# A change to a kernel

A Trainium2 kernel in raw Bass. Each change is traced through the code before it is run; then its result is given, and at the end why.

## The inputs

From the reference program:

~~~python
kernel_name = 'mk_hybrid_d2_jaxref_r8_af8f7c'
~~~

The reference program's inputs, by name, type and shape:

~~~text
L0_attn_a_x: float32 [4, 1024, 128]
L0_attn_a_W_in: float32 [512, 128]
L0_attn_a_conv_w: float32 [256, 4]
L0_attn_a_conv_b: float32 [256]
L0_attn_a_W_xproj: float32 [33, 256]
L0_attn_a_A_log: float32 [16]
L0_attn_a_D_param: float32 [256]
L0_attn_a_W_out: float32 [128, 256]
L0_attn_b_qkv_weight: float32 [384, 128]
L0_attn_b_proj_weight: float32 [128, 128]
L0_attn_b_proj_bias: float32 [128]
L0_ffn_router_W: float32 [128, 15]
L0_ffn_router_b: float32 [15]
L0_ffn_sW1: float32 [128, 128]
L0_ffn_sb1: float32 [128]
L0_ffn_sW2: float32 [128, 128]
L0_ffn_sb2: float32 [128]
L0_ffn_eW1: float32 [15, 128, 128]
L0_ffn_eb1: float32 [15, 128]
L0_ffn_eW2: float32 [15, 128, 128]
L0_ffn_eb2: float32 [15, 128]
L1_attn_a_Wq: float32 [128, 128]
L1_attn_a_Wk: float32 [128, 128]
L1_attn_a_Wv: float32 [128, 128]
L1_attn_a_Wbeta: float32 [64, 128]
L1_attn_a_bbeta: float32 [64]
L1_attn_a_Wmix: float32 [64, 128]
L1_attn_a_bmix: float32 [64]
L1_attn_a_Wout: float32 [128, 128]
L1_attn_a_bout: float32 [128]
L1_attn_a_ln_g: float32 [128]
L1_attn_a_ln_b: float32 [128]
L1_attn_b_W_qkv: float32 [384, 128]
L1_attn_b_b_qkv: float32 [384]
L1_attn_b_W_o: float32 [128, 128]
L1_attn_b_b_o: float32 [128]
L1_ffn_router_W: float32 [128, 15]
L1_ffn_router_b: float32 [15]
L1_ffn_sW1: float32 [128, 128]
L1_ffn_sb1: float32 [128]
L1_ffn_sW2: float32 [128, 128]
L1_ffn_sb2: float32 [128]
L1_ffn_eW1: float32 [15, 128, 128]
L1_ffn_eb1: float32 [15, 128]
L1_ffn_eW2: float32 [15, 128, 128]
L1_ffn_eb2: float32 [15, 128]
~~~

## The kernel

This version passes the check below. Parts that the changes do not touch are left out, as marked.

~~~python
from contextlib import ExitStack
import numpy as np
import concourse.bass as bass
from concourse import mybir
P = 128
BATCH, SEQ = 4, 1024
TILES = BATCH * SEQ // P
TPB = SEQ // P
GT = 4
BLK = GT * P
BLOCKS = TILES // GT
LN_EPS = 1e-5
# ... lines 13 to 19 left out
class Chain:
    def __init__(self, eng, sem, base=0):
        self.eng, self.sem, self.base, self.n = eng, sem, base, 0
    def link(self, ins):
        self.n += 1
        ins.then_inc(self.sem, 1)
        self.eng.wait_ge(self.sem, self.base + self.n)
class Banks:
    def __init__(self, psum):
        self.psum, self.taken = psum, 0
    def take(self, *dims):
        n = int(np.prod(dims)) // BLK
        banks = self.psum[:, self.taken:self.taken + n, :].rearrange("p n k -> p (n k)")
        self.taken += n
        letters = " ".join("abcd"[:len(dims)])
        return banks.rearrange(f"p ({letters}) -> p {letters}", **dict(zip("abcd", dims)))
def wide(col, n):
    return col.unsqueeze(len(col.shape)).to_broadcast(list(col.shape) + [n])
def shape_constants():
    ident = np.eye(P, dtype=np.float32)
# ... lines 40 to 50 left out
    return {
# ... lines 52 to 57 left out
        "mamba": {
            "sum_mid": to_target - before_mid,
            "sum_rest": (same & (t[:, None] > t[None, :])).astype(np.float32),
            "sum_sel": np.concatenate([totals, totals * (t <= middle).astype(np.float32)[:, None]], axis=1),
            "chunk_mask": totals,
            "chunk_causal": to_target,
            "ones_col": np.ones((P, 1), np.float32),
        },
# ... lines 66 to 71 stand in the diff
        "soft": {
            "sel": select_parts(),
            "shift_rows": np.stack([np.zeros(P), t % 32 < 2], axis=1).astype(np.float32),
            "head_rows": (t[:, None] // 32 == np.arange(4)[None, :]).astype(np.float32),
            "causal": later * minus,
        },
    }
def select_parts():
    sel = np.zeros((P, 2, 2, P), np.float32)
# ... lines 81 to 86 left out
class Prenorm:
    def __init__(self, nc, ctx, const, x, name, xt_ps, parities=2):
        self.nc, self.const, self.x = nc, const, x
        def sb(n, shape):
            return ctx.enter_context(nc.sbuf_tensor(f"{name}_{n}", shape, F32))
        def sem(n):
            return nc.alloc_semaphore(f"{name}_{n}")
        self.stats = sb("stats", [P, GT, 6])
        self.mv = sb("mv", [P, GT, 2])
        self.rstd = sb("rstd", [P, GT])
        self.pause = sb("pause", [1, 4])
        self.xn = sb("xn", [P, GT, P])
        self.xt = sb("xt", [P, parities, BLK])
        self.xt_ps = xt_ps
        self.stat_link, self.stats_ready = sem("stat_link"), sem("stats_ready")
        self.rstd_ready, self.xn_ready = sem("rstd_ready"), sem("xn_ready")
        self.xt_ps_ready, self.xt_ready = sem("xt_ps_ready"), sem("xt_ready")
    def statistics(self, dve, q, tile=None):
        self.moments(dve, q, tile)
        self.aggregate(dve, q)
    def moments(self, dve, q, tile=None):
        tile = tile or (lambda j: q * GT + j)
        dve.wait_ge(self.xn_ready, q)
# ... lines 110 to 122 stand in the diff
        self.nc.gpsimd.tensor_tensor(self.rstd[:, :], self.mv[:, :, 1], self.const["minus_half"][:, 0:GT],
                                     ALU.pow).then_inc(self.rstd_ready, 1)
    def scale(self, dve, q, tile=None, xn_used=None, xn_free=None):
        tile = tile or (lambda j: q * GT + j)
        dve.wait_ge(self.rstd_ready, q + 1)
        dve.wait_ge(xn_free if xn_free is not None else self.xt_ps_ready, q)
        if xn_used is not None:
            dve.wait_ge(xn_used, q)
# ... lines 131 to 133 left out
        ins.then_inc(self.xn_ready, 1)
    def transpose(self, pe, q):
        pe.wait_ge(self.xn_ready, q + 1)
        pe.wait_ge(self.xt_ready, q)
        for j in range(GT):
            ins = pe.transpose(self.xt_ps[:, j, :], self.xn[:, j, :], self.const["ident"][:, :])
        ins.then_inc(self.xt_ps_ready, 1)
    def copy(self, act, q, p, xt_used=None):
        act.wait_ge(self.xt_ps_ready, q + 1)
        if xt_used is not None:
            act.wait_ge(*xt_used)
        self.nc.scalar.copy(self.xt[:, p, :], self.xt_ps[:, :, :]).then_inc(self.xt_ready, 1)
NS = 16
SW = 32
DI = 2 * P
HALVES = 2
CONV = 4
CHUNK = 32
CHUNKS = P // CHUNK
# ... lines 153 to 157 left out
STEP_ROWS = 16
def mamba_stage(nc, x, const, w, loaded, name):
    with ExitStack() as ctx:
        def sb(n, shape, dt=F32):
            return ctx.enter_context(nc.sbuf_tensor(f"{name}_{n}", shape, dt))
        def sem(n):
            return nc.alloc_semaphore(f"{name}_{n}")
# ... lines 165 to 172 left out
def mamba_scan(nc, x, const, w, loaded, name, y, gate, xc, flag, coef_dram):
    with ExitStack() as ctx:
        def sb(n, shape, dt=F32):
            return ctx.enter_context(nc.sbuf_tensor(f"{name}_{n}", shape, dt))
        def sem(n):
            return nc.alloc_semaphore(f"{name}_{n}")
        banks = Banks(const["psum"])
        tr_ps = banks.take(GT, P)
        ring_ps = banks.take(2, BATCH, P)
        small_ps = banks.take(BLK)
        g_ps = tr_ps
        y_ps = banks.take(HALVES, BATCH, P)
        u_ps = banks.take(CHUNKS, DI)
        DBL, CUM, REST, SEL = 0, 160, 288, 416
        norm = Prenorm(nc, ctx, const, x, name + "_n", parities=1, xt_ps=tr_ps)
# ... lines 188 to 218 left out
        ring_ready, ring_used = sem("ring_ready"), sem("ring_used")
# ... lines 220 to 225 left out
        hm_ready, y_ready, y_copied = sem("hm_ready"), sem("y_ready"), sem("y_copied")
        link_sem, coef_stored, verdict_ready, sum_ready, flag_ready = (
            sem("link"), sem("coef_stored"), sem("verdict_ready"), sem("sum_ready"), sem("flag_ready"))
        out_coef_ready, conv_link, prep_link = sem("out_coef_ready"), sem("conv_link"), sem("prep_link")
        block = ctx.enter_context(nc.Block())
        RING = 6
        def tiles(eng, scan):
# ... lines 233 to 260 left out
        def _(pe):
            pe.wait_ge(*loaded)
            pe.wait_ge(init_done, 1)
            def project(a, tr_free):
# ... lines 265 to 338 left out
            def project(a):
                norm.copy(act, a, 0)
                for i in range(HALVES):
                    act.wait_ge(ring_ready, RING * a + i + 1)
                    act.wait_ge(halo_done, a)
                    nc.scalar.copy(xp[:, i, :, CONV - 1:], ring_ps[:, i, :, :]).then_inc(ring_used, 1)
                for i in range(HALVES):
                    act.wait_ge(ring_ready, RING * a + 2 + i + 1)
                    nc.scalar.activation(tz[:, i, :, :], ring_ps[:, i, :, :], ACT.Tanh, scale=0.5).then_inc(tz_done, 1)
# ... lines 348 to 354 left out
            def decays(a):
                act.wait_ge(hm_ready, a)
                act.wait_ge(sums_ready, a + 1)
                nc.scalar.activation(e_pos[:, :], small_ps[:, CUM:CUM + P], ACT.Exp)
                nc.scalar.activation(e_neg[:, :], small_ps[:, CUM:CUM + P], ACT.Exp, scale=-1.0)
                nc.scalar.activation(e_rest[:, :], small_ps[:, REST:REST + P], ACT.Exp)
                nc.scalar.activation(coef[:, 2, :], la[:, :, :], ACT.Exp)
                nc.scalar.activation(sel[:, :], small_ps[:, SEL:SEL + 2 * CHUNKS], ACT.Exp).then_inc(exps_done, 1)
# ... lines 363 to 385 left out
        def _(dve):
            dve.wait_ge(*loaded)
            dve.wait_ge(init_done, 1)
            STEPS, PREP_STEPS, CONV_STEPS = 16, 16, HALVES * (CONV - 1)
# ... lines 390 to 533 left out
def mamba_steps(nc, name, y, xc, flag, coef_dram):
    with ExitStack() as ctx:
# ... lines 536 to 540 left out
        step_link = nc.alloc_semaphore(f"{name}_step_link")
# ... lines 542 to 625 left out
def ffn_stage(nc, x, const, w, loaded, name, out=None, fetch=None):
    with ExitStack() as ctx:
        def sb(n, shape, dt=F32):
            return ctx.enter_context(nc.sbuf_tensor(f"{name}_{n}", shape, dt))
        def sem(n):
            return nc.alloc_semaphore(f"{name}_{n}")
        banks = Banks(const["psum"])
        h_ps = banks.take(2, BLK)
        y_ps = banks.take(Y_BANKS, GT, P)
        norm = Prenorm(nc, ctx, const, x, name + "_n", xt_ps=banks.take(GT, P))
# ... lines 636 to 650 left out
        h_ready, relu_done, y_ready, acc_done = sem("h_ready"), sem("relu_done"), sem("y_ready"), sem("acc_done")
# ... lines 652 to 753 left out
            def copy_x(q, p):
                norm.copy(act, q, p)
                nc.scalar.copy(xt_parts[:, p, 0, :], norm.xt_ps[:, :, :]).then_inc(xt_high, 1)
# ... lines 757 to 782 left out
        def _(dve):
            STEPS = 1 + 3 + 3
# ... lines 785 to 858 left out
BPB = BLOCKS // BATCH
def linear_attention_stage(nc, x, const, w, loaded, name):
    with ExitStack() as ctx:
        def sb(n, shape, dt=F32):
            return ctx.enter_context(nc.sbuf_tensor(f"{name}_{n}", shape, dt))
        def sem(n):
            return nc.alloc_semaphore(f"{name}_{n}")
        banks = Banks(const["psum"])
        norm = Prenorm(nc, ctx, const, x, name + "_n", xt_ps=banks.take(GT, P))
# ... lines 868 to 871 left out
        y_ps = banks.take(GT, P)
        RD = P // 4
        qt = sb("qt", [P, BPB, BLK])
        kv = sb("kv", [P, GT, 2 * P + 1])
# ... lines 876 to 882 left out
        nd_ready, ratio_link, ratio_ready = sem("nd_ready"), sem("ratio_link"), sem("ratio_ready")
        rt_ps_ready, rt_ready = sem("rt_ps_ready"), sem("rt_ready")
        y_ready, x_done = sem("y_ready"), sem("x_done")
# ... lines 886 to 900 left out
        def _(pe):
# ... lines 902 to 912 left out
            def state(q):
# ... lines 914 to 967 left out
        def _(act):
            act.wait_ge(one_set, 1)
            def copy_x(q):
                norm.copy(act, q, q % BPB, (q_ready, q - 1) if q >= BPB else None)
            def features(q):
                act.wait_ge(kv_ps_ready, q + 1)
                act.wait_ge(vk_added, q)
                for half in range(2):
                    tiles = slice(half * GT // 2, (half + 1) * GT // 2)
# ... lines 977 to 1001 left out
        def _(dve):
# ... lines 1003 to 1006 left out
            def heads(b):
                dve.wait_ge(vk_added, BPB * (b + 1))
                if b:
                    dve.wait_ge(nd_ready, BPB * b)
# ... lines 1011 to 1013 left out
            def divide(q):
                dve.wait_ge(nd_ready, q + 1)
# ... lines 1016 to 1019 left out
                nc.vector.reciprocal(rden[:, :, :], rden[:, :, :]).then_inc(ratio_link, 1)
# ... lines 1021 to 1026 left out
            def add(q):
                dve.wait_ge(y_ready, q + 1)
                dve.wait_ge(bias_added, q + 1)
                xq = x[:, q * GT:(q + 1) * GT, :]
                nc.vector.tensor_tensor(xq, y_ps[:, :, :], xq, ALU.add).then_inc(x_done, 1)
# ... lines 1032 to 1035 left out
            for q in range(0, BLOCKS, BPB):
# ... lines 1037 to 1042 left out
                    normalise(q + 4)
                add(q)
                if more:
                    heads(q // BPB + 1)
                add(q + 1)
HD4 = 4
RH = P // HD4
DECAYS = 2
# ... lines 1051 to 1059 stand in the diff
            return ctx.enter_context(nc.sbuf_tensor(f"{name}_{n}", shape, dt))
        def sem(n):
# ... lines 1062 to 1121 stand in the diff
                for dst, src in fetch[0]:
                    sp.dma_start(dst, src).then_inc(fetch[1], 16)
# ... lines 1124 to 1370 stand in the diff
                ins.then_inc(z_link, 1)
                dve.wait_ge(z_link, 2 * q + 1)
                nc.vector.memset(norm.pause[:, 0:1], 0.0)
                for j in range(GT):
# ... lines 1375 to 1423 stand in the diff
PROBS = 4
VW = 32
KTS = ((0, 4), (1, 8))
E_STEPS = 2 * sum(n for _, n in KTS)
PV_STEPS = E_STEPS // 2
PV_LAG = 4
def exp_steps():
    return [(qb, kt, pair, kt == 0, kt == n - 1) for qb, n in KTS for kt in range(n) for pair in range(HT // 2)]
# ... lines 1432 to 1434 left out
        for half in range(1 + i // GT):
# ... lines 1436 to 1443 left out
def softmax_events():
    first, second = stack_events(0, 0), stack_events(0, 1)
# ... lines 1446 to 1487 left out
def softmax_stage(nc, x, const, w, loaded, name):
    with ExitStack() as ctx:
        def sb(n, shape, dt=F32):
            return ctx.enter_context(nc.sbuf_tensor(f"{name}_{n}", shape, dt))
        def sem(n):
            return nc.alloc_semaphore(f"{name}_{n}")
        banks = Banks(const["psum"])
# ... lines 1495 to 1498 left out
        norm = Prenorm(nc, ctx, const, x, name + "_n", parities=1, xt_ps=misc_ps)
        xt = norm.xt[:, 0, :]
        sel = sb("sel", [P, HT, 2, 2, P], F32R)
        ident = sb("ident", [P, P], F32R)
# ... lines 1503 to 1512 left out
        shift = sb("shift", [P, BLK])
# ... lines 1514 to 1525 left out
        ESTEPS, MJOBS = exp_steps(), max_jobs()
# ... lines 1527 to 1535 left out
        def own_rows(eng, u, p, done):
            now = slice(p * BLK, (p + 1) * BLK)
# ... lines 1538 to 1544 left out
        def run(event, step):
            for ev in START:
                event(*ev)
            for u in range(UNITS):
                for n in range(E_STEPS):
                    step(u, n)
                    for ev in UNIT_EVENTS[u][n]:
                        event(*ev)
        block = ctx.enter_context(nc.Block())
        @block.gpsimd
        def _(pool):
# ... lines 1556 to 1558 left out
            def event(kind, *at):
# ... lines 1560 to 1566 left out
                if kind == "stat":
# ... lines 1568 to 1570 left out
                    tiles = x[:, q * GT:(q + 1) * GT, :]
# ... lines 1572 to 1755 left out
        def _(dve):
# ... lines 1757 to 1759 left out
            def event(kind, *at):
# ... lines 1761 to 1783 left out
                if kind == "m":
                    u, j = at
                    i, half, width, heads = MJOBS[j]
# ... lines 1787 to 1815 left out
                if kind == "y":
# ... lines 1817 to 1820 left out
                    xq = x[:, q * GT:(q + 1) * GT, :]
# ... lines 1822 to 1827 left out
def hybrid_kernel(nc, arrays, out):
    with ExitStack() as ctx:
# ... lines 1830 to 1849 left out
        const, const_copies = resident("const_")
        const["psum"] = ctx.enter_context(nc.psum_tensor("psum", [P, 8, BLK], F32))
# ... lines 1852 to 1855 left out
        first = [(x[:, :, :], arrays["x"].rearrange("b (t p) c -> p (b t) c", p=P))] + const_copies + mamba_copies
# ... lines 1857 to 1886 left out
def host_layout(a):
    def t(m):
        return np.swapaxes(m, -1, -2)
# ... lines 1890 to 1911 left out
    lin = {"q": t(qkv[:P]), "kv": t(qkv[P:]), "proj": t(a[m + "proj_weight"]), "proj_row": a[m + "proj_bias"][None]}
    m = "L1_attn_a_"
    c = np.arange(P)
    head, swapped = c // HD4, c // HD4 * HD4 + (c + HD4 // 2) % HD4
    rows = [a[m + "Wq"], a[m + "Wq"][swapped], a[m + "Wk"], a[m + "Wk"][swapped]]
    rows += [a[m + "Wv"][head * HD4 + i] for i in range(HD4)]
    rows += [a[m + "Wbeta"][head * DECAYS + i] for i in range(DECAYS)]
    ret = {
# ... lines 1920 to 1926 stand in the diff
    m = "L1_attn_b_"
    qkv, b = a[m + "W_qkv"], a[m + "b_qkv"]
    soft = {
        "qk": np.stack([t(qkv[:P]), t(qkv[P:2 * P])], axis=1), "v": t(qkv[2 * P:]),
        "qk_b": t(b[:2 * P].reshape(2, P)), "v_row": b[None, 2 * P:],
        "o": t(a[m + "W_o"]), "o_row": a[m + "b_o"][None],
    }
# ... lines 1934 to 1940 left out
def kernel(**inputs):
# ... lines 1942 to 1945 left out
    arrays = {n: nc.dram_tensor("in_" + n, v.shape, mybir.dt.from_np(v.dtype), kind="ExternalInput").ap()
# ... lines 1947 to 1951 left out
~~~

## The check

Each version is built for the chip and then run in the instruction-level simulator with its race detector on. The run must end, and the outputs must be finite and agree with the reference within bounds. A version can fail by a data race, a semaphore race, a deadlock, NaN or inf, wrong values, a read of memory that it has not written, or a refusal by the build. The simulator fills memory that was never written with NaN and refuses most reads of bytes that still belong to an earlier tile.

## Change 1, to the kernel above

~~~diff
--- before.py
+++ after.py
@@ -66,6 +66,8 @@
         "ret": {
             "head_sel": np.kron(np.eye(P // 4, dtype=np.float32), np.ones((4, 1), np.float32)),
             "half": np.full((P, 1), 0.5, np.float32),
+            "spread": ((t[:, None, None] // 32 == np.arange(4)[None, :, None])
+                       & (t[:, None, None] % 32 == t[None, None, :] % 32)).astype(np.float32),
             "cos": np.cos(angle),
             "sin": np.sin(angle) * np.where(d < 2, -1, 1).astype(np.float32)[:, None],
         },
@@ -110,13 +112,15 @@
         for j in range(GT):
             ins = self.nc.vector.bn_stats(self.stats[:, j, :], self.x[:, tile(j), :])
         ins.then_inc(self.stat_link, 1)
-    def aggregate(self, dve, q):
+    def aggregate(self, dve, q, negate=False):
         dve.wait_ge(self.stat_link, 2 * q + 1)
         self.nc.vector.memset(self.pause[:, 0:1], 0.0)
         for j in range(GT):
             ins = self.nc.vector.bn_aggr(self.mv[:, j, :], self.stats[:, j, :])
         ins.then_inc(self.stat_link, 1)
         dve.wait_ge(self.stat_link, 2 * q + 2)
+        if negate:
+            self.nc.vector.tensor_scalar(self.mv[:, :, 0], self.mv[:, :, 0], -1.0, None, ALU.mult)
         self.nc.vector.tensor_scalar_add(self.mv[:, :, 1], self.mv[:, :, 1], LN_EPS).then_inc(self.stats_ready, 1)
     def invert(self, pool, q):
         pool.wait_ge(self.stats_ready, q + 1)
@@ -1051,9 +1055,15 @@
 BETA_MIN, BETA_MAX = 0.85, 0.9995
 DEN_EPS = 1e-6
 STATES = HD4 + 1
-POOL_STATES = ((1, 2), (1,))
 W_V, W_BETA = 4, 8
-RING = 8
+JOBS = (0, 1, 2, 3, W_BETA, W_BETA + 1, W_V, W_V + 1, W_V + 2, W_V + 3)
+RING_BANKS = 3
+KEPT = 4
+def read_by_tanh(n):
+    return JOBS[n % len(JOBS)] >= W_BETA
+def readers_up_to(n):
+    tanh = sum(read_by_tanh(k) for k in range(n + 1))
+    return tanh if read_by_tanh(n) else n + 1 - tanh
 def retention_stage(nc, x, const, w, loaded, name, fetch=None):
     with ExitStack() as ctx:
         def sb(n, shape, dt=F32):
@@ -1062,60 +1072,50 @@
             return nc.alloc_semaphore(f"{name}_{n}")
         banks = Banks(const["psum"])
         norm = Prenorm(nc, ctx, const, x, name + "_n", xt_ps=banks.take(GT, P))
-        ring_ps = banks.take(2, BLK)
-        beta_ps = banks.take(BLK)
-        num_ps = banks.take(DECAYS, GT, HD4, RH)
-        den_ps = banks.take(4, GT, RH)
+        ring_ps = banks.take(RING_BANKS, BLK)
+        num_ps = banks.take(DECAYS, BLK)
+        small_ps = banks.take(4, P)
         y_ps = banks.take(GT, P)
-        mix_ps = beta_ps[:, 0:GT * RH].rearrange("p (t h) -> p t h", t=GT)
+        den_ps, mix_ps = small_ps[:, 0:DECAYS, :], small_ps[:, DECAYS, :]
         mix_w = sb("mix_w", [P, RH])
-        mix_b = sb("mix_b", [1, RH])
+        half_mix_b = sb("half_mix_b", [P, 1])
         half_b = sb("half_b", [P, DECAYS])
+        eps = sb("eps", [P, 1])
+        shift = sb("shift", [P, GT])
         rope_a = sb("rope_a", [P, 2, BLK])
         rope_b = sb("rope_b", [P, 2, BLK])
         rot = sb("rot", [P, 2, BLK])
         ex = sb("ex", [P, 2, BLK])
         th = sb("th", [P, DECAYS, BLK])
-        mix_th = sb("mix_th", [P, GT, RH])
+        mix_th = sb("mix_th", [P, P])
         phi = sb("phi", [P, 2, 2, BLK])
         kv = sb("kv", [P, 2, HD4, BLK])
         beta = sb("beta", [P, 2, DECAYS, BLK])
-        mix = sb("mix", [P, 2, DECAYS, GT, RH])
+        mix = sb("mix", [P, 2, DECAYS, P])
         state = sb("state", [P, DECAYS, STATES, BLK])
-        carry = sb("carry", [P, DECAYS, STATES])
-        rd = sb("rd", [P, DECAYS, GT, RH])
-        ym = sb("ym", [P, DECAYS, GT, HD4, RH])
-        ytok = sb("ytok", [P, GT, P])
-        yt = sb("yt", [P, BLK])
-        res = sb("res", [P, TILES, P])
+        prod = sb("prod", [P, STATES, BLK])
+        num = sb("num", [P, DECAYS, BLK])
+        rd = sb("rd", [P, DECAYS, P])
+        ym = sb("ym", [P, DECAYS, BLK])
+        res = sb("res", [P, KEPT, GT, P])
         z = sb("z", [P, GT, P])
         zn = sb("zn", [P, GT, P])
         z_stats = sb("z_stats", [P, GT, 6])
         z_mv = sb("z_mv", [P, GT, 2])
         z_rstd = sb("z_rstd", [P, GT])
-        weights_ready, res_ready = sem("weights_ready"), sem("res_ready")
-        ring_ready, ring_used = sem("ring_ready"), sem("ring_used")
-        beta_ps_ready, tanh_done, beta_ready, clipped = sem("beta_ps_ready"), sem("tanh_done"), sem("beta_ready"), sem("clipped")
+        z_shift = sb("z_shift", [P, GT])
+        weights_ready, shift_ready, res_ready = sem("weights_ready"), sem("shift_ready"), sem("res_ready")
+        ring_ready, ring_used, tanh_done = sem("ring_ready"), sem("ring_used"), sem("tanh_done")
+        beta_ready, clipped = sem("beta_ready"), sem("clipped")
         mix_ps_ready, mix_tanh_done, mix_ready = sem("mix_ps_ready"), sem("mix_tanh_done"), sem("mix_ready")
         rot_ready, neg_done, exp_done, phi_ready = sem("rot_ready"), sem("neg_done"), sem("exp_done"), sem("phi_ready")
-        scanned, carried, prod_dve, prod_pool = sem("scanned"), sem("carried"), sem("prod_dve"), sem("prod_pool")
-        nd_ready, den_used, div_link = sem("nd_ready"), sem("den_used"), sem("div_link")
-        ytok_ready, yt_ps_ready, yt_ready, y_ready = sem("ytok_ready"), sem("yt_ps_ready"), sem("yt_ready"), sem("y_ready")
-        z_ready, z_link, z_stats_ready, z_rstd_ready = sem("z_ready"), sem("z_link"), sem("z_stats_ready"), sem("z_rstd_ready")
-        zn_link, setup_link, x_done = sem("zn_link"), sem("setup_link"), sem("x_done")
+        scanned, den_prod, num_prod = sem("scanned"), sem("den_prod"), sem("num_prod")
+        den_ready, num_ready, num_copied, den_copied = sem("den_ready"), sem("num_ready"), sem("num_copied"), sem("den_copied")
+        inverted, rd_ready, spread_ready, ym_ready = sem("inverted"), sem("rd_ready"), sem("spread_ready"), sem("ym_ready")
+        y_ready, z_ready, z_link, z_stats_ready = sem("y_ready"), sem("z_ready"), sem("z_link"), sem("z_stats_ready")
+        z_rstd_ready, z_shift_ready, zn_ready = sem("z_rstd_ready"), sem("z_shift_ready"), sem("zn_ready")
+        gained, x_done = sem("gained"), sem("x_done")
         block = ctx.enter_context(nc.Block())
-        def exists(q):
-            return not isinstance(q, int) or 0 <= q < BLOCKS
-        def run(eng, prologue, iteration, epilogue):
-            prologue()
-            iteration(0, 0)
-            iteration(1, 1)
-            with eng.Fori(1, BATCH - 1) as b:
-                iteration(BPB * b, 0)
-                iteration(BPB * b + 1, 1)
-            iteration(BLOCKS - 2, 0)
-            iteration(BLOCKS - 1, 1)
-            epilogue()
         if fetch is not None:
             @block.sync
             def _(sp):
@@ -1124,247 +1124,289 @@
         @block.gpsimd
         def _(pool):
             pool.wait_ge(*loaded)
+            def invert(q):
+                norm.invert(pool, q)
+                pool.wait_ge(norm.rstd_ready, q + 1)
+                nc.gpsimd.tensor_tensor(shift[:, :], norm.mv[:, :, 0], norm.rstd[:, :], ALU.mult).then_inc(shift_ready, 1)
             def rotate(a):
+                pool.wait_ge(phi_ready, a)
                 for i in range(2):
-                    pool.wait_ge(ring_used, RING * a + 2 * i + 2)
-                    pool.wait_ge(phi_ready, a)
+                    pool.wait_ge(ring_used, readers_up_to(len(JOBS) * a + 2 * i + 1))
                     nc.gpsimd.tensor_tensor(rot[:, i, :], rope_a[:, i, :], rope_b[:, i, :], ALU.add)\
                         .then_inc(rot_ready, 1)
-            def products(q, p, m):
-                pool.wait_ge(carried, DECAYS * q + m + 1)
-                for s in POOL_STATES[m]:
-                    st = state[:, m, s, :]
-                    ins = nc.gpsimd.tensor_tensor(st, st, phi[:, p, 0, :], ALU.mult)
-                ins.then_inc(prod_pool, 1)
+            def keep(a):
+                pool.wait_ge(norm.xn_ready, a + 1)
+                if a >= KEPT:
+                    pool.wait_ge(z_ready, a - KEPT + 1)
+                row = [P, GT, P]
+                tiles = slice(a * GT, (a + 1) * GT)
+                nc.gpsimd.tensor_tensor(res[:, a % KEPT, :, :], norm.xn[:, :, :],
+                                        w["out_bias"][:, :].unsqueeze(1).to_broadcast(row), ALU.add)
+                nc.gpsimd.tensor_tensor(x[:, tiles, :], x[:, tiles, :], w["ln_b"][:, :].unsqueeze(1).to_broadcast(row),
+                                        ALU.add).then_inc(res_ready, 1)
             def z_power(q):
                 pool.wait_ge(z_stats_ready, q + 1)
                 nc.gpsimd.tensor_tensor(z_rstd[:, :], z_mv[:, :, 1], const["minus_half"][:, 0:GT],
                                         ALU.pow).then_inc(z_rstd_ready, 1)
-            def keep(a):
-                tiles = bass.ds(a * GT, GT)
-                pool.wait_ge(norm.xn_ready, a + 1)
-                row = [P, GT, P]
-                nc.gpsimd.tensor_tensor(res[:, tiles, :], norm.xn[:, :, :], w["out_bias"][:, :].unsqueeze(1).to_broadcast(row),
-                                        ALU.add)
-                nc.gpsimd.tensor_tensor(x[:, tiles, :], x[:, tiles, :], w["ln_b"][:, :].unsqueeze(1).to_broadcast(row),
-                                        ALU.add).then_inc(res_ready, 1)
-            def prologue():
-                norm.invert(pool, 0)
-                rotate(0)
-                keep(0)
-                norm.invert(pool, 1)
-                keep(1)
-            def iteration(q, p):
-                if exists(q + 2):
-                    norm.invert(pool, q + 2)
-                if exists(q + 1):
-                    rotate(q + 1)
-                products(q, p, 0)
-                if exists(q - 1):
-                    z_power(q - 1)
-                products(q, p, 1)
-                if exists(q + 2):
-                    keep(q + 2)
-            run(pool, prologue, iteration, lambda: z_power(BLOCKS - 1))
+                pool.wait_ge(z_rstd_ready, q + 1)
+                nc.gpsimd.tensor_tensor(z_shift[:, :], z_mv[:, :, 0], z_rstd[:, :], ALU.mult).then_inc(z_shift_ready, 1)
+            invert(0)
+            keep(0)
+            invert(1)
+            rotate(0)
+            keep(1)
+            for i in range(BLOCKS):
+                if i + 2 < BLOCKS:
+                    invert(i + 2)
+                if i + 1 < BLOCKS:
+                    rotate(i + 1)
+                if i + 2 < BLOCKS:
+                    keep(i + 2)
+                if i:
+                    z_power(i - 1)
+            z_power(BLOCKS - 1)
         @block.tensor
         def _(pe):
             pe.wait_ge(*loaded)
             pe.wait_ge(weights_ready, 3)
-            def ring(a, p, which):
+            def tokens(q):
+                norm.transpose(pe, q)
+            def ring(a, which):
+                pe.wait_ge(norm.xt_ready, a + 1)
                 for i in which:
-                    pe.wait_ge(ring_used, RING * a + max(i - 1, 0))
-                    pe.matmul(ring_ps[:, i % 2, :], w["w"][:, i, :], norm.xt[:, p, :], start=True, stop=True)\
-                        .then_inc(ring_ready, 1)
-            def decay(a, p, i):
-                pe.wait_ge(mix_tanh_done, a)
-                pe.wait_ge(tanh_done, DECAYS * a + i)
-                pe.matmul(beta_ps[:, :], w["w"][:, W_BETA + i, :], norm.xt[:, p, :], start=True, stop=True)\
-                    .then_inc(beta_ps_ready, 1)
-            def mix_logits(a, p):
-                pe.wait_ge(tanh_done, DECAYS * (a + 1))
+                    n = len(JOBS) * a + i
+                    if n >= RING_BANKS:
+                        last = n - RING_BANKS
+                        pe.wait_ge(tanh_done if read_by_tanh(last) else ring_used, readers_up_to(last))
+                    pe.matmul(ring_ps[:, n % RING_BANKS, :], w["w"][:, JOBS[i], :], norm.xt[:, a % 2, :],
+                              start=True, stop=True).then_inc(ring_ready, 1)
+            def mix_logits(a):
+                if a >= 2:
+                    pe.wait_ge(den_copied, a - 1)
                 for j in range(GT):
-                    pe.matmul(mix_ps[:, j, :], norm.xt[:, p, j * P:(j + 1) * P], mix_w[:, :], start=True, stop=False)
-                    ins = pe.matmul(mix_ps[:, j, :], const["ones"][0:1, 0:P], mix_b[:, :], start=False, stop=True)
+                    ins = pe.matmul(mix_ps[RH * j:RH * (j + 1), :], mix_w[:, :], norm.xt[:, a % 2, j * P:(j + 1) * P],
+                                    start=True, stop=True, skip_group_check=True, tile_position=(0, RH * j))
                 ins.then_inc(mix_ps_ready, 1)
             def sums(q, m):
-                pe.wait_ge(prod_dve, DECAYS * q + m + 1)
-                pe.wait_ge(prod_pool, DECAYS * q + m + 1)
-                pe.wait_ge(ytok_ready, q)
+                n = DECAYS * q + m
+                pe.wait_ge(den_prod, n + 1)
+                if m == 0:
+                    pe.wait_ge(mix_tanh_done, min(q + 2, BLOCKS))
+                    if q:
+                        pe.wait_ge(den_copied, q)
                 for j in range(GT):
-                    cols = slice(j * P, (j + 1) * P)
-                    pe.matmul(den_ps[:, m, j, :], state[:, m, 0, cols], w["head_sel"][:, :], start=True, stop=True)
-                    for c in range(HD4):
-                        ins = pe.matmul(num_ps[:, m, j, c, :], state[:, m, 1 + c, cols], w["head_sel"][:, :],
+                    ins = pe.matmul(den_ps[RH * j:RH * (j + 1), m, :], w["head_sel"][:, :], prod[:, 0, j * P:(j + 1) * P],
+                                    start=True, stop=True, skip_group_check=True, tile_position=(0, RH * j))
+                ins.then_inc(den_ready, 1)
+                pe.wait_ge(num_prod, n + 1)
+                if q:
+                    pe.wait_ge(ym_ready, n - 1)
+                for c in range(HD4):
+                    ins = pe.matmul(num_ps[RH * c:RH * (c + 1), m, :], w["head_sel"][:, :], prod[:, 1 + c, :],
+                                    start=True, stop=True, skip_group_check=True, tile_position=(0, RH * c))
+                ins.then_inc(num_ready, 1)
+            def spread(q):
+                pe.wait_ge(rd_ready, q + 1)
+                for m in range(DECAYS):
+                    pe.wait_ge(num_copied, DECAYS * q + m + 1)
+                    for j in range(GT):
+                        ins = pe.matmul(num_ps[:, m, j * P:(j + 1) * P], w["spread"][:, j, :], rd[:, m, :],
                                         start=True, stop=True)
-                ins.then_inc(nd_ready, 1)
-            def transpose_y(q):
-                pe.wait_ge(ytok_ready, q + 1)
-                pe.wait_ge(z_ready, q)
+                    ins.then_inc(spread_ready, 1)
+            def project(q):
+                pe.wait_ge(ym_ready, DECAYS * (q + 1))
+                if q:
+                    pe.wait_ge(z_ready, q)
                 for j in range(GT):
-                    ins = pe.transpose(y_ps[:, j, :], ytok[:, j, :], const["ident"][:, :])
-                ins.then_inc(yt_ps_ready, 1)
-            def project(q):
-                pe.wait_ge(yt_ready, q + 1)
-                for j in range(GT):
-                    ins = pe.matmul(y_ps[:, j, :], yt[:, j * P:(j + 1) * P], w["out"][:, :], start=True, stop=True)
+                    for m in range(DECAYS):
+                        ins = pe.matmul(y_ps[:, j, :], ym[:, m, j * P:(j + 1) * P], w["out"][:, :],
+                                        start=(m == 0), stop=(m == DECAYS - 1))
                 ins.then_inc(y_ready, 1)
-            def prologue():
-                norm.transpose(pe, 0)
-                pe.wait_ge(norm.xt_ready, 1)
-                ring(0, 0, range(4))
-                decay(0, 0, 0)
-                decay(0, 0, 1)
-                mix_logits(0, 0)
-                ring(0, 0, range(4, RING))
-                norm.transpose(pe, 1)
-            def iteration(q, p):
-                more = exists(q + 1)
-                if more:
-                    pe.wait_ge(norm.xt_ready, q + 2)
-                    ring(q + 1, 1 - p, (0, 1))
-                    decay(q + 1, 1 - p, 0)
-                if exists(q - 1):
-                    transpose_y(q - 1)
-                if more:
-                    ring(q + 1, 1 - p, (2, 3))
-                    decay(q + 1, 1 - p, 1)
-                if exists(q - 1):
-                    project(q - 1)
-                if more:
-                    mix_logits(q + 1, 1 - p)
-                sums(q, 0)
-                if exists(q + 2):
-                    norm.transpose(pe, q + 2)
-                if more:
-                    ring(q + 1, 1 - p, range(4, RING))
-                sums(q, 1)
-            def epilogue():
-                transpose_y(BLOCKS - 1)
-                project(BLOCKS - 1)
-            run(pe, prologue, iteration, epilogue)
+            tokens(0)
+            ring(0, range(6))
+            mix_logits(0)
+            ring(0, (6, 7, 8))
+            tokens(1)
+            ring(0, (9,))
+            ring(1, (0, 1, 2))
+            for i in range(BLOCKS):
+                if i + 1 < BLOCKS:
+                    ring(i + 1, (3, 4, 5))
+                if i:
+                    project(i - 1)
+                if i + 1 < BLOCKS:
+                    ring(i + 1, (6, 7, 8))
+                    mix_logits(i + 1)
+                sums(i, 0)
+                if i + 2 < BLOCKS:
+                    tokens(i + 2)
+                if i + 1 < BLOCKS:
+                    ring(i + 1, (9,))
+                if i + 2 < BLOCKS:
+                    ring(i + 2, (0, 1, 2))
+                sums(i, 1)
+                spread(i)
+            project(BLOCKS - 1)
         @block.scalar
         def _(act):
             act.wait_ge(*loaded)
             act.wait_ge(weights_ready, 3)
-            def tanh(a, i):
-                act.wait_ge(beta_ps_ready, DECAYS * a + i + 1)
-                act.wait_ge(beta_ready, a)
-                nc.scalar.activation(th[:, i, :], beta_ps[:, :], ACT.Tanh, bias=half_b[:, i:i + 1],
-                                     scale=0.5).then_inc(tanh_done, 1)
-            def sigmoids(a, p, first=False):
-                act.wait_ge(mix_ps_ready, a + 1)
-                nc.scalar.activation(mix_th[:, :, :], mix_ps[:, :, :], ACT.Tanh, scale=0.5).then_inc(mix_tanh_done, 1)
+            def scale(q):
+                act.wait_ge(shift_ready, q + 1)
+                if q:
+                    act.wait_ge(norm.xt_ps_ready, q)
+                    act.wait_ge(res_ready, q)
+                for j in range(GT):
+                    ins = nc.scalar.activation(norm.xn[:, j, :], x[:, q * GT + j, :], ACT.Identity,
+                                               scale=norm.rstd[:, j:j + 1], bias=shift[:, j:j + 1])
+                ins.then_inc(norm.xn_ready, 1)
+            def decays(a):
+                for i in range(DECAYS):
+                    act.wait_ge(ring_ready, len(JOBS) * a + 4 + i + 1)
+                    if a:
+                        act.wait_ge(beta_ready, a)
+                    nc.scalar.activation(th[:, i, :], ring_ps[:, (len(JOBS) * a + 4 + i) % RING_BANKS, :], ACT.Tanh,
+                                         bias=half_b[:, i:i + 1], scale=0.5).then_inc(tanh_done, 1)
                 act.wait_ge(tanh_done, DECAYS * (a + 1))
-                if not first:
-                    act.wait_ge(carried, DECAYS * (a - 1))
-                nc.scalar.activation(beta[:, p, :, :], th[:, :, :], ACT.Identity, bias=w["half"][:, :], scale=0.5)\
+                if a >= 2:
+                    act.wait_ge(scanned, DECAYS * (a - 1))
+                nc.scalar.activation(beta[:, a % 2, :, :], th[:, :, :], ACT.Identity, bias=w["half"][:, :], scale=0.5)\
                     .then_inc(beta_ready, 1)
-                act.wait_ge(mix_tanh_done, a + 1)
-                if not first:
-                    act.wait_ge(ytok_ready, a - 1)
-                nc.scalar.activation(mix[:, p, 0, :, :], mix_th[:, :, :], ACT.Identity, bias=w["half"][:, :], scale=0.5)
-                nc.scalar.activation(mix[:, p, 1, :, :], mix_th[:, :, :], ACT.Identity, bias=w["half"][:, :], scale=-0.5)\
-                    .then_inc(mix_ready, 1)
             def exponentials(a):
-                act.wait_ge(phi_ready, a)
+                if a:
+                    act.wait_ge(phi_ready, a)
                 for i in range(2):
                     act.wait_ge(rot_ready, 2 * a + i + 1)
                     nc.scalar.activation(ex[:, i, :], rot[:, i, :], ACT.Relu, scale=-1.0).then_inc(neg_done, 1)
                 act.wait_ge(neg_done, 2 * a + 2)
                 nc.scalar.activation(ex[:, :, :], ex[:, :, :], ACT.Exp, scale=-1.0).then_inc(exp_done, 1)
-            def copy_yt(q):
-                act.wait_ge(yt_ps_ready, q + 1)
-                act.wait_ge(y_ready, q)
-                nc.scalar.copy(yt[:, :], y_ps[:, :, :]).then_inc(yt_ready, 1)
-            def prologue():
-                norm.copy(act, 0, 0)
-                tanh(0, 0)
-                tanh(0, 1)
-                sigmoids(0, 0, first=True)
-                exponentials(0)
-                norm.copy(act, 1, 1)
-            def iteration(q, p):
-                if exists(q + 1):
-                    tanh(q + 1, 0)
-                if exists(q - 1):
-                    copy_yt(q - 1)
-                if exists(q + 1):
-                    tanh(q + 1, 1)
-                    sigmoids(q + 1, 1 - p)
-                    exponentials(q + 1)
-                if exists(q + 2):
-                    norm.copy(act, q + 2, p, (ring_ready, RING * (q + 1)))
-            run(act, prologue, iteration, lambda: copy_yt(BLOCKS - 1))
+            def mixture(a):
+                act.wait_ge(mix_ps_ready, a + 1)
+                if a:
+                    act.wait_ge(mix_ready, a)
+                nc.scalar.activation(mix_th[:, :], mix_ps, ACT.Tanh, bias=half_mix_b[:, :], scale=0.5)\
+                    .then_inc(mix_tanh_done, 1)
+                act.wait_ge(mix_tanh_done, a + 1)
+                if a >= 2:
+                    act.wait_ge(rd_ready, a - 1)
+                nc.scalar.activation(mix[:, a % 2, 0, :], mix_th[:, :], ACT.Identity, bias=w["half"][:, :], scale=0.5)
+                nc.scalar.activation(mix[:, a % 2, 1, :], mix_th[:, :], ACT.Identity, bias=w["half"][:, :], scale=-0.5)\
+                    .then_inc(mix_ready, 1)
+            def copy_num(q, m):
+                n = DECAYS * q + m
+                act.wait_ge(num_ready, n + 1)
+                if q:
+                    act.wait_ge(ym_ready, n - 1)
+                nc.scalar.copy(num[:, m, :], num_ps[:, m, :]).then_inc(num_copied, 1)
+            def copy_den(q):
+                act.wait_ge(den_ready, DECAYS * (q + 1))
+                if q:
+                    act.wait_ge(spread_ready, DECAYS * q)
+                nc.scalar.activation(rd[:, :, :], den_ps, ACT.Identity, bias=eps[:, :]).then_inc(den_copied, 1)
+            def scale_z(q):
+                act.wait_ge(z_shift_ready, q + 1)
+                if q:
+                    act.wait_ge(x_done, q)
+                for j in range(GT):
+                    ins = nc.scalar.activation(zn[:, j, :], z[:, j, :], ACT.Identity,
+                                               scale=z_rstd[:, j:j + 1], bias=z_shift[:, j:j + 1])
+                ins.then_inc(zn_ready, 1)
+            def copy_x(q):
+                norm.copy(act, q, q % 2)
+            scale(0)
+            copy_x(0)
+            scale(1)
+            decays(0)
+            mixture(0)
+            exponentials(0)
+            copy_x(1)
+            for i in range(BLOCKS):
+                if i + 2 < BLOCKS:
+                    scale(i + 2)
+                if i + 1 < BLOCKS:
+                    decays(i + 1)
+                    mixture(i + 1)
+                    exponentials(i + 1)
+                copy_num(i, 0)
+                if i + 2 < BLOCKS:
+                    copy_x(i + 2)
+                if i:
+                    scale_z(i - 1)
+                copy_den(i)
+                copy_num(i, 1)
+            scale_z(BLOCKS - 1)
         @block.vector
         def _(dve):
+            nc.vector.memset(eps[:, :], DEN_EPS)
             dve.wait_ge(*loaded)
             nc.vector.tensor_tensor(mix_w[:, :], w["mix"][:, 0, :], w["mix"][:, 1, :], ALU.subtract).then_inc(weights_ready, 1)
-            nc.vector.tensor_tensor(mix_b[:, :], w["mix_b"][:, 0, :], w["mix_b"][:, 1, :], ALU.subtract)\
+            nc.vector.tensor_scalar(half_mix_b[:, :], w["mix_b"][:, 0:1], w["mix_b"][:, 1:2], 0.5, ALU.subtract, ALU.mult)\
                 .then_inc(weights_ready, 1)
             nc.vector.tensor_scalar(half_b[:, :], w["b"][:, :], 0.5, None, ALU.mult).then_inc(weights_ready, 1)
-            def rope(a, p):
-                now = slice(p * BLK, (p + 1) * BLK)
+            def statistics(q):
+                norm.moments(dve, q)
+                norm.aggregate(dve, q, negate=True)
+            def rope(a):
+                now = slice(a % 2 * BLK, (a % 2 + 1) * BLK)
+                if a:
+                    dve.wait_ge(rot_ready, 2 * a)
                 for i in range(4):
-                    dve.wait_ge(ring_ready, RING * a + i + 1)
-                    dve.wait_ge(rot_ready, 2 * a)
+                    n = len(JOBS) * a + i
+                    dve.wait_ge(ring_ready, n + 1)
                     dst, table = (rope_a, w["cos"]) if i % 2 == 0 else (rope_b, w["sin"])
-                    nc.vector.tensor_tensor(dst[:, i // 2, :], ring_ps[:, i % 2, :], table[:, now], ALU.mult)\
+                    nc.vector.tensor_tensor(dst[:, i // 2, :], ring_ps[:, n % RING_BANKS, :], table[:, now], ALU.mult)\
                         .then_inc(ring_used, 1)
-            def features(a, p, first=False):
+            def features(a):
+                p = a % 2
                 dve.wait_ge(beta_ready, a + 1)
                 nc.vector.tensor_scalar(beta[:, p, :, :], beta[:, p, :, :], BETA_MIN, BETA_MAX, ALU.max, ALU.min)\
                     .then_inc(clipped, 1)
                 dve.wait_ge(exp_done, a + 1)
-                if not first:
-                    dve.wait_ge(prod_pool, DECAYS * (a - 1))
                 nc.vector.scalar_tensor_tensor(phi[:, p, :, :], rot[:, :, :], 0.0, ex[:, :, :], ALU.max, ALU.add)\
                     .then_inc(phi_ready, 1)
-            def key_values(a, p):
                 dve.wait_ge(phi_ready, a + 1)
                 for c in range(HD4):
-                    dve.wait_ge(ring_ready, RING * a + W_V + c + 1)
-                    nc.vector.tensor_tensor(kv[:, p, c, :], ring_ps[:, c % 2, :], phi[:, p, 1, :], ALU.mult)\
+                    n = len(JOBS) * a + 6 + c
+                    dve.wait_ge(ring_ready, n + 1)
+                    nc.vector.tensor_tensor(kv[:, p, c, :], ring_ps[:, n % RING_BANKS, :], phi[:, p, 1, :], ALU.mult)\
                         .then_inc(ring_used, 1)
-            def scans(q, p, m):
-                n = DECAYS * q + m
-                if m == 0:
-                    dve.wait_ge(ring_used, RING * (q + 1))
-                    dve.wait_ge(clipped, q + 1)
-                    dve.wait_ge(nd_ready, DECAYS * q)
+            def scans(q, m):
+                p, n = q % 2, DECAYS * q + m
+                dve.wait_ge(clipped, q + 1)
+                dve.wait_ge(ring_used, readers_up_to(len(JOBS) * (q + 1) - 1))
+                if p:
+                    dve.wait_ge(scanned, n - 1)
                 for s in range(STATES):
                     ins = nc.vector.tensor_tensor_scan(
                         state[:, m, s, :], beta[:, p, m, :], phi[:, p, 1, :] if s == 0 else kv[:, p, s - 1, :],
-                        0.0 if p == 0 else carry[:, m, s:s + 1], ALU.mult, ALU.add)
+                        state[:, m, s, BLK - 1:BLK] if p else 0.0, ALU.mult, ALU.add)
                 ins.then_inc(scanned, 1)
                 dve.wait_ge(scanned, n + 1)
-                nc.vector.tensor_copy(carry[:, m, :], state[:, m, :, BLK - 1]).then_inc(carried, 1)
-                dve.wait_ge(carried, n + 1)
+                if n:
+                    dve.wait_ge(num_ready, n)
                 for s in range(STATES):
-                    if s in POOL_STATES[m]:
-                        continue
-                    st = state[:, m, s, :]
-                    ins = nc.vector.tensor_tensor(st, st, phi[:, p, 0, :], ALU.mult)
-                ins.then_inc(prod_dve, 1)
-            def divide(q, p):
-                dve.wait_ge(nd_ready, DECAYS * (q + 1))
-                chain = Chain(dve, div_link, 3 * q)
-                nc.vector.tensor_scalar_add(rd[:, :, :, :], den_ps[:, 0:DECAYS, :, :], DEN_EPS).then_inc(den_used, 1)
-                dve.wait_ge(den_used, q + 1)
-                chain.link(nc.vector.reciprocal(rd[:, :, :, :], rd[:, :, :, :]))
+                    ins = nc.vector.tensor_tensor(prod[:, s, :], state[:, m, s, :], phi[:, p, 0, :], ALU.mult)
+                    if s == 0:
+                        ins.then_inc(den_prod, 1)
+                ins.then_inc(num_prod, 1)
+            def invert(q):
+                dve.wait_ge(den_copied, q + 1)
+                nc.vector.reciprocal(rd[:, :, :], rd[:, :, :]).then_inc(inverted, 1)
+                dve.wait_ge(inverted, q + 1)
                 dve.wait_ge(mix_ready, q + 1)
-                chain.link(nc.vector.tensor_tensor(rd[:, :, :, :], rd[:, :, :, :], mix[:, p, :, :, :], ALU.mult))
+                nc.vector.tensor_tensor(rd[:, :, :], rd[:, :, :], mix[:, q % 2, :, :], ALU.mult).then_inc(rd_ready, 1)
+            def divide(q):
+                if q:
+                    dve.wait_ge(y_ready, q)
                 for m in range(DECAYS):
-                    ins = nc.vector.tensor_tensor(ym[:, m, :, :, :], num_ps[:, m, :, :, :],
-                                                  rd[:, m, :, :].unsqueeze(2).to_broadcast([P, GT, HD4, RH]), ALU.mult)
-                chain.link(ins)
-                dve.wait_ge(yt_ps_ready, q)
-                y0, y1 = (ym[:, m, :, :, :].rearrange("p t c h -> p t (c h)") for m in range(DECAYS))
-                nc.vector.tensor_tensor(ytok[:, :, :], y0, y1, ALU.add).then_inc(ytok_ready, 1)
+                    dve.wait_ge(spread_ready, DECAYS * q + m + 1)
+                    nc.vector.tensor_tensor(ym[:, m, :], num_ps[:, m, :], num[:, m, :], ALU.mult).then_inc(ym_ready, 1)
             def add_residual(q):
                 dve.wait_ge(res_ready, q + 1)
                 dve.wait_ge(y_ready, q + 1)
-                nc.vector.tensor_tensor(z[:, :, :], y_ps[:, :, :], res[:, bass.ds(q * GT, GT), :], ALU.add)\
-                    .then_inc(z_ready, 1)
+                if q:
+                    dve.wait_ge(zn_ready, q)
+                nc.vector.tensor_tensor(z[:, :, :], y_ps[:, :, :], res[:, q % KEPT, :, :], ALU.add).then_inc(z_ready, 1)
                 dve.wait_ge(z_ready, q + 1)
                 for j in range(GT):
                     ins = nc.vector.bn_stats(z_stats[:, j, :], z[:, j, :])
@@ -1375,49 +1417,38 @@
                     ins = nc.vector.bn_aggr(z_mv[:, j, :], z_stats[:, j, :])
                 ins.then_inc(z_link, 1)
                 dve.wait_ge(z_link, 2 * q + 2)
+                nc.vector.tensor_scalar(z_mv[:, :, 0], z_mv[:, :, 0], -1.0, None, ALU.mult)
                 nc.vector.tensor_scalar_add(z_mv[:, :, 1], z_mv[:, :, 1], LN_EPS).then_inc(z_stats_ready, 1)
             def finish(q):
-                dve.wait_ge(z_rstd_ready, q + 1)
-                chain = Chain(dve, zn_link, 2 * q)
-                for j in range(GT):
-                    ins = nc.vector.tensor_scalar(zn[:, j, :], z[:, j, :], z_mv[:, j, 0:1], z_rstd[:, j:j + 1],
-                                                  ALU.subtract, ALU.mult)
-                chain.link(ins)
-                chain.link(nc.vector.tensor_tensor(zn[:, :, :], zn[:, :, :],
-                                                   w["ln_g"][:, :].unsqueeze(1).to_broadcast([P, GT, P]), ALU.mult))
-                xq = x[:, bass.ds(q * GT, GT), :]
+                dve.wait_ge(zn_ready, q + 1)
+                nc.vector.tensor_tensor(zn[:, :, :], zn[:, :, :], w["ln_g"][:, :].unsqueeze(1).to_broadcast([P, GT, P]),
+                                        ALU.mult).then_inc(gained, 1)
+                dve.wait_ge(gained, q + 1)
+                xq = x[:, q * GT:(q + 1) * GT, :]
                 nc.vector.tensor_tensor(xq, xq, zn[:, :, :], ALU.add).then_inc(x_done, 1)
-                dve.wait_ge(x_done, q + 1)
-            def prologue():
-                norm.statistics(dve, 0)
-                norm.scale(dve, 0)
-                rope(0, 0)
-                features(0, 0, first=True)
-                key_values(0, 0)
-                norm.statistics(dve, 1)
-                norm.scale(dve, 1, xn_used=res_ready)
-            def iteration(q, p):
-                if exists(q + 2):
-                    norm.statistics(dve, q + 2)
-                if exists(q + 1):
-                    rope(q + 1, 1 - p)
-                scans(q, p, 0)
-                if exists(q - 1):
-                    add_residual(q - 1)
-                if exists(q + 2):
-                    norm.scale(dve, q + 2, xn_used=res_ready)
-                scans(q, p, 1)
-                if exists(q + 1):
-                    features(q + 1, 1 - p)
-                if exists(q + 1):
-                    key_values(q + 1, 1 - p)
-                if exists(q - 1):
-                    finish(q - 1)
-                divide(q, p)
-            def epilogue():
-                add_residual(BLOCKS - 1)
-                finish(BLOCKS - 1)
-            run(dve, prologue, iteration, epilogue)
+            statistics(0)
+            statistics(1)
+            rope(0)
+            features(0)
+            for i in range(BLOCKS):
+                if i + 2 < BLOCKS:
+                    statistics(i + 2)
+                if i + 1 < BLOCKS:
+                    rope(i + 1)
+                if i:
+                    divide(i - 1)
+                scans(i, 0)
+                if i:
+                    add_residual(i - 1)
+                if i + 1 < BLOCKS:
+                    features(i + 1)
+                scans(i, 1)
+                if i:
+                    finish(i - 1)
+                invert(i)
+            divide(BLOCKS - 1)
+            add_residual(BLOCKS - 1)
+            finish(BLOCKS - 1)
 HEADS, HD = 16, 8
 HT = 4
 UNITS = BATCH * HT
@@ -1920,7 +1951,7 @@
         "w": np.stack([t(r) for r in rows], axis=1),
         "b": a[m + "bbeta"].reshape(RH, DECAYS)[head],
         "mix": a[m + "Wmix"].reshape(RH, DECAYS, P).transpose(2, 1, 0),
-        "mix_b": t(a[m + "bmix"].reshape(1, RH, DECAYS)),
+        "mix_b": np.tile(a[m + "bmix"].reshape(RH, DECAYS), (GT, 1)),
         "out": t(a[m + "Wout"]).reshape(RH, HD4, P).transpose(1, 0, 2).reshape(P, P), "out_bias": a[m + "bout"][None],
         "ln_g": a[m + "ln_g"][None], "ln_b": a[m + "ln_b"][None],
     }
~~~

### Trace

1. Hunks in order.
   - `shape_constants`: a new resident `spread` of [128, 4, 128], 2 KiB per partition.
   - `aggregate`: an optional in-place negation of `mv[:, :, 0]`.
   - Ret constants: `POOL_STATES` and `RING` go; `JOBS`, `RING_BANKS = 3`, `KEPT = 4` and two counting helpers come.
   - Buffers: new PSUM layout, plus `prod`, `num`, `shift`, `eps`, `z_shift`; `res` shrinks; `carry`, `ytok` and `yt` go.
   - All five engine programs are rewritten and unrolled; LN scaling moves to ScalarE.
   - Host: `mix_b` becomes [128, 2].

2. PSUM: xt 1 + ring 3 + num 2 + small 1 + y 1 = 8 banks, exactly the tensor. SBUF: `prod` +10 KiB, `num` +4, `spread` +2, `res` 16 to 8, `ytok` and `yt` −4: about +4 KiB net. The stage's own tiles come to about 112 KiB; the resident total is left out, so no sum can be formed.

3. Layout. `head_sel` is [128, 32], so den lands at partition 32j+h, over 128 tokens. mix uses the same placement, and `np.tile(..., (GT, 1))` gives its bias at 32j+h. num lands at 32c+h over 512 tokens. `spread[p, j, d]` is 1 when p//32 = j and p%32 = d%32, so it sends rd row 32j+h to every 32c+h for token block j. Rows of `out` are transposed to (c, h). The values agree. Moving tiles are at most 512 columns, and column starts are 0/32/64/96, as the Trainium skill's TensorE page requires.

4. Does PSUM accumulation break? mix, den, num and spread are single start/stop matmuls. `project` runs m=0 with start, then m=1, for one j before the next j. The Trainium skill's PSUM page says a start clears bits, not data, so finished groups in y's bank survive.

5. Ring counts. Each block has 8 VectorE readers and 2 tanh readers. Job 3 waits reader 0: `ring_used` ≥ 1. Job 7 waits job 4: `tanh_done` ≥ 1. Job 13 waits job 10: 11−2 = 9, the first increment of `rope(1)`. Job 22 waits job 19: 20−4 = 16, the end of block 1's kv. VectorE consumes in order rope(a), kv(a), rope(a+1), so each count names the right reader. `rotate(a)` waits 8a+2 and 8a+4, the two halves of rope.

6. Prenorm. Is the negated mean visible to GpSimd? It precedes the `stats_ready` instruction on VectorE's FIFO, with the wait `stat_link` ≥ 2q+2 before it. `invert` also waits `rstd_ready` before multiplying. `moments(q+1)` waits `xn_ready` ≥ q+1, after ScalarE consumed shift q, so `mv`, `rstd` and `shift` are free. `scale(q)` waits `xt_ps_ready` and `res_ready` at q, so `xn` is free of transpose and keep. `keep` touches x only after `xn_ready` a+1. `res` slot a%4 waits `z_ready` ≥ a−3, raised by `add_residual(a-4)`.

7. xt parity has no explicit xt-used wait. `copy_x(2)` overwrites xt[0]; it waits `xt_ps_ready` ≥ 3. `tokens(2)` follows ring(0, 9) and mix_logits(0) on TensorE, whose matmuls complete in program order. Closed.

8. The shared small bank. mix_logits(1) has no `den_copied` wait; can it overwrite mix 0 while it is read? Before it, ring job 17 waits `tanh_done` ≥ 3, raised by decays(1), which follows mixture(0) on ScalarE. For a ≥ 2, `den_copied` ≥ a−1 comes from copy_den(a−2), which follows mixture(a−1). `sums(q, 0)` waits `mix_tanh_done` ≥ min(q+2, 8), and `den_copied` ≥ q. copy_den waits both `den_ready` increments. So ScalarE reads and TensorE writes in this bank do not overlap.

9. num banks. copy_num(q,m) follows `num_ready`; spread waits `num_copied`; ym waits `spread_ready`; the next num matmul waits `ym_ready` ≥ n−1 = 2(q−1)+m+1, the reader of that same bank. `num` is overwritten under the same count. `ym` waits `y_ready` ≥ q. `rd` is overwritten after `spread_ready` ≥ 2q.

10. Scan. For p=1 the initial operand is `state[:, m, s, BLK-1:BLK]` in the output row itself. `scanned` ≥ n−1 covers scan n−2, the previous block's same m. The scalar is an initial value, needed before the last column is written. Earlier products of that state are covered by `num_ready` ≥ n−1, waited at the previous scan. `prod` waits `num_ready` ≥ n before reuse; the den matmuls precede num on TensorE. phi[p] of block q−2 was last read by products that `num_ready` also covers. beta[p] waits `scanned` ≥ 2(a−1).

11. Tail LN: `z` waits `zn_ready` ≥ q, `zn` waits `x_done` ≥ q, `z_power` waits its own `z_rstd_ready`. z_rstd and z_shift are rewritten only after `z_stats_ready`, itself after `zn_ready` q. `eps` is written on VectorE before the `weights_ready` increments that ScalarE waits for.

12. Deadlock, startup: scale(0), tokens(0), copy_x(0), ring 0–5 with rope(0). keep(0) releases scale(1). rotate(0) follows invert(1), so exponentials(0) is fed; mix_logits(0) precedes ring 6. kv(0) then releases ring 9 and 10–12, with copy_x(1) after exponentials(0). No circle.

13. Middle trip i=2: ring 33–35 with rope(3), divide(1), project(1); decays(3) needs `scanned` 4, mixture(3) needs `rd_ready` 2, both from trip 1. sums(2,0) needs scans(2,0), whose `num_ready` 4 is old. tokens(4) then copy_x(4); keep(4) needs `z_ready` 1. scale_z(1) needs add_residual(1), after project(1). copy_den(2) and copy_num(2,1) feed invert(2) and spread(2). Last trip: `min` caps the mix wait at 8, and project(7), divide(7), scale_z(7) and finish(7) follow in order.

14. Semaphores: each has one incrementing engine; 35 replace 33 here. Names are defined within the stage. The generic loading of `spread` and `mix_b` is left out.

15. Nothing printed fails. The riskiest access is the shared small bank, closed by `pe.wait_ge(mix_tanh_done, min(q + 2, BLOCKS))` and the `den_copied` waits. The remaining risk is unseen resident space or builder rules; the forecast is a pass.

Verdict before the run: it passes the check (chance of passing: 83 in 100).

### Result

The version passed the check.

## Why change 1 passed

A near version failed with a data race:

~~~text
PsumBankConflict: PSUM bank conflict (core 0): PE WRITE(psum) and the earlier Activation READ(psum) both use PSUM bank 6, partitions 0-31, and nothing orders them: the earlier instruction is Activation instruction #531 and engine PE is only synchronized with Activation instructions through #526.
Prior Instruction I-7561 : ACT Activation wait:S[ret_mix_ready]>=1 out=[dt.float32@ret_mix_th_set:[[128, 128], [1, 128]]] in=[dt.float32@psum_set+3328:[[4096, 128], [1, 128]], dt.float32@ret_half_mix_b_set:[[1, 128], [1, 1]], 0.5, 0] func=ActivationFunctionType.Tanh  update:S[ret_mix_tanh_done]++1
[cut]
~~~

From that version to this one:

~~~diff
--- before.py
+++ after.py
@@ -1182,6 +1182,6 @@
                               start=True, stop=True).then_inc(ring_ready, 1)
             def mix_logits(a):
-                if a:
-                    pe.wait_ge(mix_tanh_done, a)
+                if a >= 2:
+                    pe.wait_ge(den_copied, a - 1)
                 for j in range(GT):
                     ins = pe.matmul(mix_ps[RH * j:RH * (j + 1), :], mix_w[:, :], norm.xt[:, a % 2, j * P:(j + 1) * P],
@@ -1191,6 +1191,8 @@
                 n = DECAYS * q + m
                 pe.wait_ge(den_prod, n + 1)
-                if q and m == 0:
-                    pe.wait_ge(den_copied, q)
+                if m == 0:
+                    pe.wait_ge(mix_tanh_done, min(q + 2, BLOCKS))
+                    if q:
+                        pe.wait_ge(den_copied, q)
                 for j in range(GT):
                     ins = pe.matmul(den_ps[RH * j:RH * (j + 1), m, :], w["head_sel"][:, :], prod[:, 0, j * P:(j + 1) * P],
@@ -1316,6 +1318,6 @@
             scale(1)
             decays(0)
+            mixture(0)
             exponentials(0)
-            mixture(0)
             copy_x(1)
             for i in range(BLOCKS):
@@ -1324,6 +1326,6 @@
                 if i + 1 < BLOCKS:
                     decays(i + 1)
+                    mixture(i + 1)
                     exponentials(i + 1)
-                    mixture(i + 1)
                 copy_num(i, 0)
                 if i + 2 < BLOCKS:
~~~

The place where it could most easily break is PSUM bank 6, `small_ps`, which holds both `den_ps` and `mix_ps`. The two use disjoint columns, but the Trainium skill's PSUM page says that any two engines on the same bank and quadrant at once collide, so the bank is what must be ordered.

On TensorE `mix_logits(i + 1)` precedes `sums(i, 0)`. The den matmuls can therefore start while ScalarE's tanh in `mixture(i + 1)` still reads the bank. The line that prevents this is `pe.wait_ge(mix_tanh_done, min(q + 2, BLOCKS))` at m == 0; for q = 0 it waits for 2, which is the tanh of `mixture(1)`.

The near version's message names that read: offset 3328 is 6 × 512 + 256, so `mix_ps`, with `ret_mix_ready`>=1, so a = 1. The PE instruction is cut. It is likely the j = 0 den matmul of `sums(0, 0)`: partitions 0-31, with no mix wait at q = 0 there. `mix_logits(2)` already waited for `mix_tanh_done` 2.

The dropped `pe.wait_ge(mix_tanh_done, a)` is covered for a >= 2 by `sums(a-2, 0)`, and `den_copied` >= a-1 orders the den read. For a = 1, job 17 waits for `tanh_done` 3, which follows `mixture(0)` on ScalarE.

On a chip. No chip run of this version is shown, and a pass in the simulator leaves that open.

The trace in hindsight. The forecast was right. Step 8 decided it: it treated den and mix as one bank and quoted the wait that the near version lacked.

Step 1 is false in "All five engine programs are rewritten": the sync program is unchanged context, so four are (GpSimd, TensorE, ScalarE, VectorE). Nothing rested on it. Step 13 lists `project(7)` before `divide(7)` as following in order, but `project(7)` waits for `ym_ready` 16, which `divide(7)` raises; the forecast did not depend on it.

The recounts hold: 8 banks, +4 KiB, `ring_used` 9 and 16, and 35 semaphores for 33.

The result settles the two doubts that rested on left-out lines: resident space in step 2 and the loading of `spread` and `mix_b` in step 14.

To carry over. When a change packs tiles of two producers into one PSUM bank, check each TensorE write against every other engine's pending read of that bank and quadrant, disjoint columns included, and work out the first trip's wait value by hand.
